# Hand-ordered drain of the attention and cross-score pipeline on the tensor, scalar and vector engines

A Trainium2 kernel in raw Bass, reviewed for correctness before it was run.

## The reference

~~~python
import numpy as np
import jax
import jax.numpy as jnp
def _softmax(x, axis=-1):
    return jax.nn.softmax(x, axis=axis)
def _gelu(x):
    return jax.nn.gelu(x, approximate=True)
def _silu(x):
    return jax.nn.silu(x)
def _sigmoid(x):
    return jax.nn.sigmoid(x)
def _layernorm(x, axis=-1, eps=1e-05):
    m = jnp.mean(x, axis=axis, keepdims=True)
    v = jnp.var(x, axis=axis, keepdims=True)
    return (x - m) / jnp.sqrt(v + eps)
def _scatter_add(tgt, idx, src, axis=0):
    return tgt.at[idx].add(src)
def _segment_sum(src, seg, n):
    return jax.ops.segment_sum(src, seg, n)
kernel_name = 'mk_decoder_postln_d1_seqx_r8_d3d1ed'
def setup_inputs(seed: int=0):
    np.random.seed(seed)
    _w = jnp.asarray
    def _rec_inputs():
        import jax
        import jax.numpy as jnp
        _rk = jax.random.key(seed)
        x = 7.22e-05 + 1 * jax.random.normal(jax.random.fold_in(_rk, 1), (64, 64, 256), jnp.float32)
        _lenS = 64 - jax.random.randint(jax.random.fold_in(_rk, 7), (64,), 0, max(1, 64 // 4) + 1, jnp.int32)
        _lenS2 = 64 - jax.random.randint(jax.random.fold_in(_rk, 8), (64,), 0, max(1, 64 // 4) + 1, jnp.int32)
        _ctx_2048P = jax.random.normal(jax.random.fold_in(_rk, 11), (64, 16, 256), jnp.float32)
        _ctx_2048c = jax.random.dirichlet(jax.random.fold_in(_rk, 511), 0.3 * jnp.ones((16,), jnp.float32), (64, 64))
        _ctx_2048t = jnp.einsum('bsk,bkd->bsd', _ctx_2048c, _ctx_2048P)
        _ctx_2048t = _ctx_2048t * jax.lax.rsqrt(jnp.mean(jnp.square(_ctx_2048t)) + 1e-12) * 0.953939
        ctx_2048 = 4.13588e-05 + 0.999923 * (_ctx_2048t + 0.3 * jax.random.normal(jax.random.fold_in(_rk, 611), (64, 64, 256), jnp.float32))
        return (x, ctx_2048)
    x, ctx_2048 = _rec_inputs()
    def _L0_attn_setup():
        import jax, jax.numpy as jnp
        import numpy as np
        B, S, D, H = (2, 256, 256, 16)
        HD = D // H
        NEG = jnp.float32(-1000000000.0)
        key = jax.random.key(seed)
        ks = jax.random.split(key, 6)
        slopes = np.array([2 ** (-8.0 * (i + 1) / H) for i in range(H)], dtype=np.float32)
        return {'hidden_states': jax.random.normal(ks[0], (B, S, D), jnp.float32), 'qkv_w': jax.random.normal(ks[1], (3 * D, D), jnp.float32) * (1.0 / np.sqrt(D)), 'qkv_b': jax.random.normal(ks[2], (3 * D,), jnp.float32) * 0.01, 'out_w': jax.random.normal(ks[3], (D, D), jnp.float32) * (1.0 / np.sqrt(D)), 'out_b': jax.random.normal(ks[4], (D,), jnp.float32) * 0.01, 'alibi_slopes': jnp.asarray(slopes)}
    _L0_attn_all = _L0_attn_setup()
    _L0_attn_in = {k: v for k, v in _L0_attn_all.items() if k in ('qkv_w', 'qkv_b', 'out_w', 'out_b', 'alibi_slopes')}
    del _L0_attn_all
    def _L0_xattn_setup():
        import jax, jax.numpy as jnp
        import numpy as np
        B, S, DIM, HD = (4, 128, 256, 128)
        H = DIM // HD
        GN_EPS = 0.001
        def _decay_masks(n_heads, seq_len):
            gam = 1.0 - 2.0 ** (-5.0 - jnp.arange(n_heads, dtype=jnp.float32))
            idx = jnp.arange(seq_len, dtype=jnp.float32)
            expo = idx[None, :] - idx[:, None]
            D = jnp.where(expo[None, :, :] <= 0, gam[:, None, None] ** expo[None, :, :], 0.0)
            return D / jnp.sqrt(D.sum(axis=-1))[:, None, :]
        key = jax.random.key(seed)
        ks = jax.random.split(key, 8)
        x = jax.random.normal(ks[0], (B, S, DIM), dtype=jnp.float32)
        k = jax.random.normal(ks[1], (B, S, DIM), dtype=jnp.float32)
        v = jax.random.normal(ks[2], (B, S, DIM), dtype=jnp.float32)
        Wh = jax.random.normal(ks[3], (H, HD, HD), dtype=jnp.float32) / np.sqrt(HD)
        wg_w = jax.random.normal(ks[4], (DIM, DIM), dtype=jnp.float32) / np.sqrt(DIM)
        wo_w = jax.random.normal(ks[5], (DIM, DIM), dtype=jnp.float32) / np.sqrt(DIM)
        gn_gamma = jnp.ones((DIM,), dtype=jnp.float32)
        gn_beta = jnp.zeros((DIM,), dtype=jnp.float32)
        return {'x': x, 'k': k, 'v': v, 'Wh': Wh, 'wg_w': wg_w, 'wo_w': wo_w, 'gn_gamma': gn_gamma, 'gn_beta': gn_beta}
    _L0_xattn_all = _L0_xattn_setup()
    _L0_xattn_in = {k: v for k, v in _L0_xattn_all.items() if k in ('Wh', 'wg_w', 'wo_w', 'gn_gamma', 'gn_beta')}
    del _L0_xattn_all
    def _L0_ffn_setup():
        import jax, jax.numpy as jnp
        import numpy as np
        B, S, H = (2, 64, 256)
        E, I, K = (64, 176, 6)
        NS = 2
        SH_I = I * NS
        key = jax.random.key(seed)
        ks = jax.random.split(key, 6)
        s = 0.02
        return {'hidden_states': jax.random.normal(ks[0], (B, S, H), jnp.float32), 'gate_w': jax.random.normal(ks[1], (E, H), jnp.float32) * s, 'experts_w1': jax.random.normal(ks[2], (E, I, H), jnp.float32) * s, 'experts_w2': jax.random.normal(ks[3], (E, H, I), jnp.float32) * s, 'shared_gate_up': jax.random.normal(ks[4], (2 * SH_I, H), jnp.float32) * s, 'shared_down': jax.random.normal(ks[5], (H, SH_I), jnp.float32) * s}
    _L0_ffn_all = _L0_ffn_setup()
    _L0_ffn_in = {k: v for k, v in _L0_ffn_all.items() if k in ('gate_w', 'experts_w1', 'experts_w2', 'shared_gate_up', 'shared_down')}
    del _L0_ffn_all
    return {'x': x, 'ctx_2048': ctx_2048, 'L0_attn_qkv_w': _L0_attn_in['qkv_w'], 'L0_attn_qkv_b': _L0_attn_in['qkv_b'], 'L0_attn_out_w': _L0_attn_in['out_w'], 'L0_attn_out_b': _L0_attn_in['out_b'], 'L0_attn_alibi_slopes': _L0_attn_in['alibi_slopes'], 'L0_xattn_Wh': _L0_xattn_in['Wh'], 'L0_xattn_wg_w': _L0_xattn_in['wg_w'], 'L0_xattn_wo_w': _L0_xattn_in['wo_w'], 'L0_xattn_gn_gamma': _L0_xattn_in['gn_gamma'], 'L0_xattn_gn_beta': _L0_xattn_in['gn_beta'], 'L0_ffn_gate_w': _L0_ffn_in['gate_w'], 'L0_ffn_experts_w1': _L0_ffn_in['experts_w1'], 'L0_ffn_experts_w2': _L0_ffn_in['experts_w2'], 'L0_ffn_shared_gate_up': _L0_ffn_in['shared_gate_up'], 'L0_ffn_shared_down': _L0_ffn_in['shared_down']}
def reference(x, ctx_2048, L0_attn_qkv_w, L0_attn_qkv_b, L0_attn_out_w, L0_attn_out_b, L0_attn_alibi_slopes, L0_xattn_Wh, L0_xattn_wg_w, L0_xattn_wo_w, L0_xattn_gn_gamma, L0_xattn_gn_beta, L0_ffn_gate_w, L0_ffn_experts_w1, L0_ffn_experts_w2, L0_ffn_shared_gate_up, L0_ffn_shared_down):
    import jax
    import jax.numpy as jnp
    def _L0_attn_ref(hidden_states, qkv_w, qkv_b, out_w, out_b, alibi_slopes):
        import jax, jax.numpy as jnp
        import numpy as np
        B, S, D, H = (2, 256, 256, 16)
        HD = D // H
        NEG = jnp.float32(-1000000000.0)
        b, s, d = hidden_states.shape
        qkv = hidden_states @ qkv_w.T + qkv_b
        q, k, v = jnp.split(qkv, 3, axis=-1)
        q = q.reshape(b, s, H, HD)
        k = k.reshape(b, s, H, HD)
        v = v.reshape(b, s, H, HD)
        scale = 1.0 / np.sqrt(HD)
        scores = jnp.einsum('bqhd,bkhd->bhqk', q, k) * scale
        pos = jnp.arange(s)
        rel = (pos[None, :] - pos[:, None]).astype(jnp.float32)
        bias = alibi_slopes[:, None, None] * rel
        causal = pos[None, :] <= pos[:, None]
        scores = jnp.where(causal[None, None], scores + bias[None], NEG)
        attn = jax.nn.softmax(scores, axis=-1)
        out = jnp.einsum('bhqk,bkhd->bqhd', attn, v).reshape(b, s, d)
        out = out @ out_w.T + out_b
        return out
    def _L0_xattn_ref(x, k, v, Wh, wg_w, wo_w, gn_gamma, gn_beta):
        import jax, jax.numpy as jnp
        import numpy as np
        B, S, DIM, HD = (4, 128, 256, 128)
        H = DIM // HD
        GN_EPS = 0.001
        def _decay_masks(n_heads, seq_len):
            gam = 1.0 - 2.0 ** (-5.0 - jnp.arange(n_heads, dtype=jnp.float32))
            idx = jnp.arange(seq_len, dtype=jnp.float32)
            expo = idx[None, :] - idx[:, None]
            D = jnp.where(expo[None, :, :] <= 0, gam[:, None, None] ** expo[None, :, :], 0.0)
            return D / jnp.sqrt(D.sum(axis=-1))[:, None, :]
        b, s, dim = x.shape
        h, hd, _ = Wh.shape
        xh = x.reshape(b, s, h, hd)
        kh = k.reshape(b, s, h, hd)
        vh = v.reshape(b, s, h, hd)
        Q = jnp.einsum('bshd,hde->bshe', xh, Wh)
        K = jnp.einsum('bshd,hde->bshe', kh, Wh)
        V = jnp.einsum('bshd,hde->bshe', vh, Wh)
        scores = jnp.einsum('bshe,bthe->bhst', Q, K) / jnp.sqrt(jnp.float32(hd))
        Dn = _decay_masks(h, s)
        masked = scores * Dn[None, :, :, :]
        A = jnp.maximum(jnp.abs(masked.sum(axis=0)), 1.0)
        O = jnp.einsum('hst,bthe->bshe', A, V).reshape(b, s, dim)
        mu = O.mean(axis=-1, keepdims=True)
        var = O.var(axis=-1, keepdims=True)
        Y = (O - mu) / jnp.sqrt(var + GN_EPS) * gn_gamma + gn_beta
        W = jax.nn.relu(x @ wg_w)
        return W * Y @ wo_w
    def _L0_ffn_ref(hidden_states, gate_w, experts_w1, experts_w2, shared_gate_up, shared_down):
        import jax, jax.numpy as jnp
        import numpy as np
        B, S, H = (2, 64, 256)
        E, I, K = (64, 176, 6)
        NS = 2
        SH_I = I * NS
        orig_shape = hidden_states.shape
        x = hidden_states.reshape(-1, orig_shape[-1])
        router_logits = x @ gate_w.T
        probs = jax.nn.softmax(router_logits, axis=-1)
        topk_w, topk_idx = jax.lax.top_k(probs, K)
        topk_w = topk_w / jnp.sum(topk_w, axis=-1, keepdims=True)
        combine = jnp.sum(jax.nn.one_hot(topk_idx, E, dtype=x.dtype) * topk_w[..., None], axis=1)
        h = jax.nn.silu(jnp.einsum('th,eih->tei', x, experts_w1))
        y = jnp.einsum('tei,ehi->teh', h, experts_w2)
        routed_out = jnp.einsum('teh,te->th', y, combine)
        gu = x @ shared_gate_up.T
        g, u = jnp.split(gu, 2, axis=-1)
        shared_out = jax.nn.silu(g) * u @ shared_down.T
        return (routed_out + shared_out).reshape(orig_shape)
    x = _layernorm(x + _L0_attn_ref(x, L0_attn_qkv_w, L0_attn_qkv_b, L0_attn_out_w, L0_attn_out_b, L0_attn_alibi_slopes), axis=-1)
    x = _layernorm(x + _L0_xattn_ref(x, ctx_2048, ctx_2048, L0_xattn_Wh, L0_xattn_wg_w, L0_xattn_wo_w, L0_xattn_gn_gamma, L0_xattn_gn_beta), axis=-1)
    x = _layernorm(x + _L0_ffn_ref(x, L0_ffn_gate_w, L0_ffn_experts_w1, L0_ffn_experts_w2, L0_ffn_shared_gate_up, L0_ffn_shared_down), axis=-1)
    return x
_drawn_inputs = setup_inputs
def setup_inputs(seed=0):
    import zlib
    import numpy as np
    out = dict(_drawn_inputs(seed))
    spreads = {'L0_xattn_gn_gamma': (1.0, 0.2), 'L0_xattn_gn_beta': (0.0, 0.1)}
    factors = {'L0_attn_qkv_b': 4.73,
     'L0_attn_out_b': 6.032,
     'L0_ffn_gate_w': 3.251,
     'L0_ffn_experts_w1': 3.101,
     'L0_ffn_experts_w2': 3.077,
     'L0_ffn_shared_gate_up': 2.843,
     'L0_ffn_shared_down': 2.843}
    for name, (base, spread) in spreads.items():
        noise = np.random.default_rng([zlib.crc32(name.encode()), seed]).standard_normal(out[name].shape)
        drawn = base * np.exp(spread * noise) if base else spread * noise
        out[name] = jnp.asarray(drawn.astype(out[name].dtype))
    for name, factor in factors.items():
        out[name] = (out[name] * factor).astype(out[name].dtype)
    return out
~~~

## The kernel before

This version passed the check below.

Parts that the change does not touch are left out, as marked.

~~~python
from contextlib import ExitStack
import math
import numpy as np
import concourse.bass as bass
from concourse import mybir
F32 = mybir.dt.float32
BF16 = mybir.dt.bfloat16
I32 = mybir.dt.int32
U32 = mybir.dt.uint32
ACT = mybir.ActivationFunctionType
ALU = mybir.AluOpType
AX = mybir.AxisListType.X
P = 128
B, S, D = 64, 64, 256
T = B * S
NT = T // P
H, HD = 16, 16
VD = HD + 1
RH = 2
E, I, K = 64, 176, 6
IC = I // 2
SH = 2 * I
SC = 3
SE = (0, P, SH - P)
BLOCKS = T * K // P + E
FILL = 4
BW = BLOCKS + 8
WS1, WS2 = 4, 8
ROW = D + 3 * K
ON_PE = 4
NOWHERE = 1 << 20
SPARE = BLOCKS - 1
HUGE = 3e38
CHOSEN = 1 << 16
ORD = NT + 1
ORDER = [8 * m + 2 * g + par for g in range(4) for m in range(2) for par in range(2)]
LN_EPS, GN_EPS = 1e-5, 1e-3
PAGE = ("need", "start", "filled", "beyond", "taken", "base", "place", "moved", "kept", "top")
PER_TILE = {"pt_ready": 2, "pt_evac": 2, "w1_copied": 4, "w2_copied": 4, "h_ready": 2, "gu_ready": 2, "uplace_done": 2, "page_steps": len(PAGE)}
IM = 128
IR = I - IM
IQ = 64
W1 = 2 * (IM + IQ)
UW = W1 + 2 * D
QUAD_CREDIT = {"ux_evac": 4, "silu_done": 5, "y_evac": 6}
CREDIT = 6
def decoder_layer(nc, a, out):
    listd = nc.dram_tensor("expert_rows", ((BLOCKS + 1) * P, ROW), F32, kind="Internal").ap()
    yd = nc.dram_tensor("expert_results", (T * K, D), F32, kind="Internal").ap()
    with ExitStack() as ctx:
        def sb(name, shape, dt=F32):
            return ctx.enter_context(nc.sbuf_tensor(name, shape, dt))
        sems = {}
        def sem(name):
            if name not in sems:
                sems[name] = ctx.enter_context(nc.semaphore(name))
# ... lines 57 to 66 left out
        def credit(eng, *names):
            for name in names:
                eng.sem_inc(sem(name), QUAD_CREDIT.get(name, CREDIT) * PER_TILE.get(name, 1))
        def drain(lags, ways, since, until=None):
            deep = -(-max(l for l, _ in lags) // ways) * ways
            for s in range(NT + since, NT + (deep if until is None else until)):
                for l, f in lags:
                    if 0 <= s - l < NT:
                        f((s - l) // ways, (s - l) % ways)
        def tiles(eng, lags, ways=2, until=None, ahead=0):
            deep = max(ahead, -(-max(l for l, _ in lags) // ways) * ways)
            for s in range(deep):
# ... lines 79 to 81 left out
            with eng.Fori(0, (NT - deep) // ways) as i:
                for r in range(ways):
                    for l, f in lags:
                        f(i + (deep + r - l) // ways, (r - l) % ways)
            drain(lags, ways, 0, until)
        def but_last(f):
            def stage(k, u):
                if not (isinstance(k, int) and 2 * k + u == NT - 1):
                    f(k, u)
            return stage
        def expert_of(group, v):
            return (group & (E - 1)) + ((group >> (4 + 2 * v)) & 3) if v else group & (E - 1)
# ... lines 94 to 283 left out
        uplace_s = [sb(f"uplace_s{u}", [P, 4, 2]) for u in range(2)]
        uweight = [sb(f"uweight{u}", [P, 4]) for u in range(2)]
        udest = [sb(f"udest{u}", [P, 4], I32) for u in range(2)]
        y6_flat = xtall[:].rearrange("p t c n -> p (t c n)")[:, 0:4 * K * D].rearrange("p (b n) -> p b n", b=4)
        y6 = [y6_flat[:, b, :].rearrange("p (k n) -> p k n", k=K) for b in range(4)]
        psum = ctx.enter_context(nc.psum_tensor("psum", [P, 8, 512], F32))
        def bank(i, n=2):
            return psum[:, i, 0:n * P].rearrange("p (c n) -> p c n", c=n)
        ps_q, ps_k = ([psum[:, 0, (2 * m + i) * P:(2 * m + i + 1) * P] for m in range(2)] for i in range(2))
        ps_s = psum[:, 1:5, 0:4 * S]
        ps_r = psum[:, 1, D:2 * D]
        ps_pt = bank(5, 4)
        ps_o = psum[:, 6, 0:H * VD]
        ps_v, ps_ot = bank(7, 4)[:, 0:2, :], bank(7, 4)[:, 2:4, :]
        ps_a = psum[:, 2, D:D + RH * S].rearrange("p (h s) -> p h s", h=RH)
        ps_bt, ps_bm = (psum[:, i, D:2 * D].rearrange("p (c n) -> p c n", c=2) for i in (3, 4))
        ps_ad = psum[:, 5, 0:RH * S].rearrange("p (h s) -> p h s", h=RH)
        ps_z, ps_w = bank(0), psum[:, 0, D:2 * D].rearrange("p (c n) -> p c n", c=2)
        ps_co, ps_ct, ps_cr, ps_sd = psum[:, 1, 0:D], bank(2), psum[:, 3, 0:D], psum[:, 3, D:2 * D]
        ps_lg, ps_before, ps_total = (psum[:, 4, i * E:(i + 1) * E] for i in range(3))
        ps_x2t, ps_g, ps_u = bank(5), bank(6, SC), bank(7, SC)
        ps_taken = psum[0:E, 4, 0:NT]
        ps_start, ps_cum, ps_exp = psum[0:E, 5, 0:E], psum[0:E, 5, E:2 * E + 1], psum[:, 4, E:E + BW]
        ps_page, ps_first, ps_order = psum[0:ORD, 1, 0:BW], psum[0:ORD, 2, 0:BW], psum[0:E, 0, 0:BW]
        ps_ux = psum[:, 0:2, :]
        ps_hm, ps_hr = psum[:, 2, :], psum[:, 3, 0:2 * P]
        ps_uy = psum[:, 4:8, 0:D]
        ps_sum = [psum[:, i, 0:D] for i in range(4)]
        block = ctx.enter_context(nc.Block())
        def rows(t):
            return bass.ds(t * P, P)
        def slot(buf, t):
            names = "bcd"[:len(buf.shape) - 2]
            spaced = " ".join(names)
            return buf[:, bass.ds(t, 1)].rearrange(f"p a {spaced} -> p (a {names[0]}) {' '.join(names[1:])}")
        def load(eng, dst, src, name):
            eng.dma_start(dst, src).then_inc(sem(name), 16)
        def ld(name, k, u, n=1):
            return sem(f"{name}{u}"), 16 * n * (k + 1)
        def stored(name, k, u):
            return sem(f"{name}{u}"), 16 * (k + 1)
        def prime(eng, *names):
            for name in names:
                n = primed[0]
                primed[0] += 1
                eng.dma_start(junk[0:1, n:n + 1], a["ident"][0:1, n:n + 1]).then_inc(sem(name), 16)
        def rows_landed(k, u):
            return sem(f"scatter{u}"), 16 * K * (k + 1)
        def two(stage):
            return lambda k, u: stage(2 * k + u // 2, u % 2)
        primed = [0]
        late_consts = [(t_[:], src) for name, (t_, src) in consts.items()
                       if name not in qkv_consts + bias_consts + first_consts]
        late_consts += [(sdn[:, 0:2, :], a["sdn_t"][0:2 * P, :].rearrange("(c p) n -> p c n", p=P)),
                        (sdn[3 * P - SH:, 2, :], a["sdn_t"][2 * P:, :])]
        n_qkv, n_bias, n_first, n_late = (16 * len(x) for x in (qkv_consts, bias_consts, first_consts, late_consts))
        def load_consts(eng, name, wanted):
            for c in wanted:
                eng.dma_start(consts[c][0][:], consts[c][1]).then_inc(sem(name), 16)
        def settle(eng):
            eng.sem_inc(sem("waits_passed"), 1)
        @block.sync
        def _(sp):
            load_consts(sp, "qkv_consts", qkv_consts[0:1])
            for t in range(2):
                load(sp, xt[t][:], a["x_t"][:, t * P:(t + 1) * P].rearrange("(c p) n -> p c n", p=P), f"xt_ld{t}")
            load_consts(sp, "first_consts", first_consts)
            sp.wait_ge(sem("zeroed"), 4)
            def load_a(k, u):
                t = 2 * k + u
                sp.wait_ge(*ev("xnb_done", t - 2))
                load(sp, xn[u][:], a["x"][rows(2 * k + u), :], f"xn_ld{u}")
            def fill(k, u):
                for i in range(2):
                    sp.dma_start(listd[bass.ds((2 * (2 * k + u) + i) * FILL * P, FILL * P), :]
                                 .rearrange("(h p) n -> p h n", p=P), zeros[:]).then_inc(sem("filled"), 16)
                if isinstance(k, int) and 2 <= 2 * k + u < 6:
                    for dst, src in late_consts[2 * k + u - 2::4]:
                        sp.dma_start(dst, src).then_inc(sem("late_consts"), 16)
            def load_b(k, u):
                t = 2 * k + u
                sp.wait_ge(*ev("a_added", t - 2))
                load(sp, cbt[u][:], a["ctx_t"][:, bass.ds(t * P, P)].rearrange("(c p) n -> p c n", p=P), f"cbt_ld{u}")
            tiles(sp, [(6, load_b), (0, load_a), (0, fill)])
            def load_c(k, u):
                t = 4 * k + u
                sp.wait_ge(*ev("zw_ready", t - 4))
                load(sp, cn[u], a["ctx"][rows(t), :], f"cn_ld{u}")
            sp.wait_ge(*ev("s_ready", NT - 1))
            tiles(sp, [(0, load_c)], ways=4)
            prime(sp, "out_st0", "out_st1", "out_st2", "out_st3")
            sp.wait_ge(*ev("zw_ready", NT - 1))
            def load_up(e, i):
                sp.dma_start(ring1[:, i, :], a["w_experts"][bass.ds(e, 1), :, 0:W1].rearrange("a p n -> (a p) n"))\
                  .then_inc(sem("w1_ld"), 16)
            def load_down(e, i):
                sp.dma_start(ring2[:, i, :], a["w_experts"][bass.ds(e, 1), :, W1:UW].rearrange("a p n -> (a p) n"))\
# ... lines 381 to 419 left out
        def _(pe):
# ... lines 421 to 424 left out
            pe.wait_ge(sem("qkv_consts"), n_qkv)
            def project_v(k, u):
                t = 2 * k + u
                pe.wait_ge(*ev("v_evac", t - 1))
                pe.wait_ge(*ev("ot_evac", t - 3))
                if isinstance(t, int) and t == 1:
                    pe.wait_ge(sem("first_consts"), n_first)
# ... lines 432 to 440 left out
                q.then_inc(sem("v_ready"), 1)
            def project_qk(k, u):
                t = 2 * k + u
                pe.wait_ge(*ld("xt_ld", k, u))
                pe.wait_ge(*ev("q_evac", t - 1))
                for m in range(2):
                    for ps, first_col in ((ps_q, 0), (ps_k, D)):
# ... lines 448 to 451 left out
                q.then_inc(sem("qk_ready"), 1)
            def prob_transpose(h):
                def stage(k, u):
                    t = 2 * k + u
                    if h == 0:
                        pe.wait_ge(*ev("exp_done", t))
                    pe.wait_ge(*half("pt_evac", t + h - 1, 1 - h))
                    for g in range(4):
                        g2 = 4 * h + g
                        q = pe.transpose(ps_pt[:, g, :], prob[u][:, 2 * g2:2 * g2 + 2, :]
                                         .rearrange("p a s -> p (a s)"), ident[:])
                    q.then_inc(sem("pt_ready"), 1)
                return stage
            def out_project(k, u):
                t = 2 * k + u
                pe.wait_ge(*ev("ot_evac", t))
                pe.wait_ge(*clipped("s_read", t + 2))
                pe.wait_ge(*ev("ln1_sum", t - 1))
                for c in range(2):
                    q = pe.matmul(ps_r, ot[u][:, c, :], wout[:, c, :], start=c == 0, stop=c == 1)
                q.then_inc(sem("r_ready"), 1)
            def scores(k, u):
                t = 2 * k + u
                pe.wait_ge(*ev("q_evac", t))
                pe.wait_ge(*ev("s_read", t - 1))
                pe.wait_ge(*ev("xbt_evac", t - 5))
                pe.wait_ge(*ev("mxt_evac", t - 6))
                if not isinstance(t, int) or t > 6:
                    pe.wait_ge(*ev("a_kept", t - 7))
# ... lines 481 to 487 left out
                q.then_inc(sem("s_ready"), 1)
            def out_transpose(k, u):
                t = 2 * k + u
                pe.wait_ge(*ev("o_norm", t))
                pe.wait_ge(*clipped("v_evac", t + 2))
                for c in range(2):
                    q = pe.transpose(ps_ot[:, c, :], on[u][:, c * P:(c + 1) * P], ident[:])
                q.then_inc(sem("ot_ready"), 1)
            def attend(k, u):
                t = 2 * k + u
                pe.wait_ge(*ev("pt_evac", t))
                pe.wait_ge(*ev("v_evac", t))
                pe.wait_ge(*ev("o_norm", t - 1))
                for g in range(8):
                    for b in range(2):
                        q = pe.matmul(ps_o[b * S:(b + 1) * S, 2 * VD * g:2 * VD * (g + 1)],
                                      pt[u][:, g, b * S:(b + 1) * S], vbd[u][:, b, 2 * VD * g:2 * VD * (g + 1)],
                                      start=True, stop=True)
                q.then_inc(sem("o_ready"), 1)
            def b_transpose(k, u):
                t = 2 * k + u
                pe.wait_ge(*ev("ln1_done", t))
                pe.wait_ge(*clipped("s_read", t + 4))
                pe.wait_ge(*ev("xbt_evac", t - 1))
                for c in range(2):
                    q = pe.transpose(ps_bt[:, c, :], xb[u][:, c * P:(c + 1) * P], ident[:])
                q.then_inc(sem("xbt_ready"), 1)
            def b_mix(k, u):
                t = 2 * k + u
                pe.wait_ge(*ev("xbt_evac", t))
                pe.wait_ge(*ev("mxt_evac", t - 1))
                if isinstance(t, int) and t == 0:
                    pe.wait_ge(sem("m2_done"), 1)
                for h in range(RH):
                    q = pe.matmul(ps_bm[:, h, :], m2[:, h, :], slot(xtall, t)[:, h, :], start=True, stop=True)
                q.then_inc(sem("mxt_ready"), 1)
            def b_scores(k, u):
                t = 2 * k + u
                pe.wait_ge(*ev("mxt_evac", t))
                pe.wait_ge(*ld("cbt_ld", k, u))
                pe.wait_ge(*clipped("s_read", t + 6))
                pe.wait_ge(*ev("a_kept", t - 1))
                for h in range(RH):
                    for b in range(2):
                        own = slice(b * S, (b + 1) * S)
                        q = pe.matmul(ps_a[own, h, :], cbt[u][:, h, own], mxt[u][:, h, own], start=True, stop=True)
                q.then_inc(sem("a_added"), 1)
            tiles(pe, [(1, project_v), (8, b_scores), (6, b_transpose), (7, b_mix), (2, prob_transpose(0)), (4, out_project),
                       (1, scores), (2, prob_transpose(1)), (3, out_transpose), (0, project_qk), (2, attend)])
            pe.wait_ge(*ev("ln1_sum", NT - 1))
            pe.wait_ge(sem("late_consts"), n_late)
            pe.wait_ge(*ev("a_kept", NT - 1))
            for h in range(RH):
                q = pe.matmul(ps_ad[:, h, :], pair[:], adiag[:, h, :], start=True, stop=True)
            q.then_inc(sem("ad_ready"), 1)
            pe.wait_ge(sem("abd_done"), 2)
            def c_z_gate(k, u):
                t = 4 * k + u
                pe.wait_ge(*ld("cn_ld", k, u))
                pe.wait_ge(*ev("w_evac", t - 1))
                for h in range(RH):
                    q = pe.matmul(ps_z[:, h, :], cn[u][:, h * P:(h + 1) * P], abd[:, h, :], start=True, stop=True)
                for m in range(2):
                    for c in range(2):
                        q = pe.matmul(ps_w[:, m, :], wg[:, c, m * P:(m + 1) * P], slot(xtall, t)[:, c, :],
                                      start=c == 0, stop=c == 1)
                q.then_inc(sem("zw_ready"), 1)
            def c_out(k, u):
                t = 2 * k + u
                pe.wait_ge(*ev("z_evac", t))
                pe.wait_ge(*ev("gn_done", t - 1))
                for h in range(RH):
                    q = pe.matmul(ps_co[:, h * P:(h + 1) * P], zt[u][:, h, :], wh[:, h, :], start=True, stop=True)
                q.then_inc(sem("co_ready"), 1)
            def c_transpose(k, u):
                t = 2 * k + u
                pe.wait_ge(*ev("gn_done", t))
                pe.wait_ge(*ev("yt_done", t - 1))
                for c in range(2):
                    q = pe.transpose(ps_ct[:, c, :], ln["gn", u][5][:, c * P:(c + 1) * P], ident[:])
                q.then_inc(sem("ct_ready"), 1)
            def c_project(k, u):
                t = 2 * k + u
                pe.wait_ge(*ev("gt_done", t))
                pe.wait_ge(*ev("xsh_done", t - 4))
                for c in range(2):
                    q = pe.matmul(ps_cr, gt[u][:, c, :], wo[:, c, :], start=c == 0, stop=c == 1)
                q.then_inc(sem("cr_ready"), 1)
            def x2_transpose(k, u):
                t = 4 * k + u
                pe.wait_ge(*ev("ln2_done", t))
                pe.wait_ge(*ev("x2t_evac", t - 1))
                for c in range(2):
                    q = pe.transpose(ps_x2t[:, c, :], row[u][:, c * P:(c + 1) * P], ident[:])
                q.then_inc(sem("x2t_ready"), 1)
            def router(k, u):
                t = 2 * k + u
# ... lines 585 to 595 left out
            def shared_up(g):
                ps = (ps_g, ps_u)[g]
                def stage(k, u):
                    t = 2 * k + u
                    if g == 0:
# ... lines 601 to 609 left out
                    q.then_inc(sem("gu_ready"), 1)
                return stage
            def shared_down(k, u):
                t = 2 * k + u
# ... lines 614 to 619 left out
            tiles(pe, [(0, c_z_gate), (4, two(ranks)), (2, two(c_project)), (3, x2_transpose), (0, two(c_out)),
                       (1, two(c_transpose)), (3, two(router)), (4, two(but_last(shared_up(0)))), (5, two(shared_down)),
                       (4, two(but_last(shared_up(1))))], 4, until=4)
            pe.wait_ge(*paged("kept", NT - 1))
            pe.matmul(ps_taken, kept_pages[:], ident[:, 0:NT], start=True, stop=True).then_inc(sem("taken_ready"), 1)
# ... lines 625 to 690 left out
        def _(act):
            load_consts(act, "qkv_consts", qkv_consts[1:])
            load_consts(act, "bias_consts", bias_consts)
            act.preload_act_table(ACT.Exp)
            credit(act, "v_evac", "ln1_done", "gn_done", "ln2_done", "ln3_done", "q_evac", "exp_done", "pt_evac", "ot_evac", "xbt_evac", "z_evac", "w_evac", "yt_done",
                   "x2t_evac", "lg_evac", "ntop_done", "above_done", "tope_done", "th_done",
                   "silu_done", "y_evac", "pair_root")
# ... lines 698 to 706 left out
            def norm_apply(name, t, u, src, dst=None):
                act.wait_ge(*ev(name + "_rstd", t))
                _, _, _, _, rs, y = ln[name, u]
                act.activation(y[:] if dst is None else dst, src, ACT.Identity, bias=shift[name, u][1][:],
                               scale=rs[:]).then_inc(sem(name + "_done"), 1)
            def apply1(k, u):
                act.wait_ge(*ev("xb_kept", 2 * k + u - 2))
                act.wait_ge(*ev("xbt_ready", 2 * k + u - 2))
                norm_apply("ln1", 2 * k + u, u, ln["ln1", u][0][:], xb[u][:])
            def q_evac(k, u):
                t = 2 * k + u
                act.wait_ge(*ev("k_evac", t))
                act.wait_ge(*ev("s_ready", t - 2))
                for m in range(2):
                    q = act.activation(qt[u][:, m, :], ps_q[m], ACT.Identity, bias=bqs[:, m:m + 1], scale=float(HD) ** -0.5)
                q.then_inc(sem("q_evac"), 1)
            def exps(k, u):
                t = 2 * k + u
                act.wait_ge(*ev("centred", t))
                act.activation(prob[u][:], prob[u][:], ACT.Exp).then_inc(sem("exp_done"), 1)
            def pt_evac(h):
                def stage(k, u):
                    t = 2 * k + u
                    if h == 0:
                        act.wait_ge(*ev("o_ready", t - 2))
                    act.wait_ge(*half("pt_ready", t, h))
                    act.activation(pt[u][:, 4 * h:4 * h + 4, :], ps_pt, ACT.Copy).then_inc(sem("pt_evac"), 1)
                return stage
            def v_evac(k, u):
                t = 2 * k + u
                act.wait_ge(*ev("v_ready", t))
                act.wait_ge(*ev("o_ready", t - 2))
                if isinstance(t, int) and t == 1:
                    act.wait_ge(sem("first_consts"), n_first)
                    act.wait_ge(sem("m2_ready"), 1)
                    act.activation(m2[:], ps_ot, ACT.Copy).then_inc(sem("m2_done"), 1)
                for par in range(2):
                    own = slice(par * S, (par + 1) * S)
                    q = act.activation(vbd[u][own].rearrange("p b (g a d) -> p b g a d", a=2, d=VD)[:, :, :, par, 0:HD],
                                       ps_v[own].rearrange("p b (g d) -> p b g d", d=HD), ACT.Copy)
                q.then_inc(sem("v_evac"), 1)
            def ot_evac(k, u):
                t = 2 * k + u
                act.wait_ge(*ev("ot_ready", t))
                act.wait_ge(*ev("r_ready", t - 2))
                for c in range(2):
                    q = act.activation(ot[u][:, c, :], ps_ot[:, c, :], ACT.Identity, bias=bv[:, c:c + 1])
                q.then_inc(sem("ot_evac"), 1)
            def xbt_evac(k, u):
                t = 2 * k + u
                act.wait_ge(*ev("xbt_ready", t))
                act.activation(slot(xtall, t), ps_bt, ACT.Copy).then_inc(sem("xbt_evac"), 1)
            tiles(act, [(3, exps), (2, v_evac), (2, q_evac), (7, xbt_evac), (3, pt_evac(0)), (0, load_xt), (6, apply1),
                        (3, pt_evac(1)), (4, ot_evac)])
            act.wait_ge(sem("late_consts"), n_late)
            def z_evac(k, u):
                t = 2 * k + u
                act.wait_ge(*ev("zw_ready", t))
                act.wait_ge(*ev("co_ready", t - 2))
                act.activation(zt[u][:], ps_z, ACT.Copy).then_inc(sem("z_evac"), 1)
            def w_evac(k, u):
                t = 2 * k + u
                act.wait_ge(*ev("zw_ready", t))
                act.wait_ge(*ev("gt_done", t - 2))
                act.activation(wt[u][:], ps_w, ACT.Relu).then_inc(sem("w_evac"), 1)
            def pair_sqrt(t, u):
                act.wait_ge(*clipped("gn_ve", t))
                act.wait_ge(*ev("ln2_ve", t - 2))
                act.wait_ge(*ev("pair_rstd", t - 2))
                act.activation(pair_rt[u][:], pair_ve[u][:], ACT.Sqrt).then_inc(sem("pair_root"), 1)
            def pair_root(k, u):
                pair_sqrt(2 * k + u, u)
            def group_apply(k, u):
                t = 2 * k + u
                act.wait_ge(*ev("ct_ready", t - 2))
                act.wait_ge(*ev("pair_done", t))
                act.activation(ln["gn", u][5][:], ps_co, ACT.Identity, bias=pair_sh[u][:, 0:1],
                               scale=pair_rs[u][:, 0:1]).then_inc(sem("gn_done"), 1)
            def apply2(k, u):
                t = 4 * k + u
                if isinstance(t, int) and t >= NT - 2:
                    pair_sqrt(t + 2, u % 2)
                if not isinstance(k, int) or k > 0:
                    act.wait_ge(*rows_landed(k - 1, u))
                act.wait_ge(*ev("xsh_done", t - 4))
                act.activation(row[u][:, D + K:D + 2 * K], slot(places, t), ACT.Copy)
                act.wait_ge(*ev("pair_done", t + 2))
                own = u % 2
                act.activation(row[u][:, 0:D], ln["ln2", u % 2][0][:], ACT.Identity, bias=pair_sh[own][:, 1:2],
                               scale=pair_rs[own][:, 1:2]).then_inc(sem("ln2_done"), 1)
            def scale_shift(k, u):
                t = 2 * k + u
                act.wait_ge(*ev("ct_ready", t))
                act.wait_ge(*ev("gt_done", t - 2))
                for c in range(2):
                    q = act.activation(yt[u][:, c, :], ps_ct[:, c, :], ACT.Identity, bias=beta[:, c:c + 1],
                                       scale=gamma[:, c:c + 1])
                q.then_inc(sem("yt_done"), 1)
            def x2t_evac(k, u):
                t = 2 * k + u
                act.wait_ge(*ev("x2t_ready", t))
                act.wait_ge(*ev("gu_ready", t - 2))
# ... lines 809 to 886 left out
        def _(pool):
# ... lines 888 to 897 left out
            def rstd(name, col, ways=2):
                def stage(k, u):
                    t = ways * k + u
                    _, _, mv, ve, rs, _ = ln[name, u]
# ... lines 902 to 909 left out
                    pool.tensor_tensor(sh_[:], nm[:], rs[:], ALU.mult).then_inc(sem(name + "_rstd"), 1)
                return stage
            def add_bias(k, u):
                t = 2 * k + u
# ... lines 914 to 948 left out
        def _(dve):
# ... lines 950 to 959 left out
            dve.memset(sdn[0:32, 2, :], 0.0).then_inc(sem("zeroed"), 1)
            credit(dve, "k_evac", "s_read", "max_done", "centred", "rinv_done", "o_norm", "ln1_sum",
                   "ln1_stat", "ln1_mv", "mxt_evac", "gn_stat", "gn_mv", "gt_done",
                   "ln2_sum", "ln2_stat", "ln2_mv", "top_done", "topi_done",
                   "gn_ve", "ln2_ve", "gn_nm", "ln2_nm", "pair_rstd", "pair_done", "topm_done", "rest_done", "mask_done", "page_steps",
# ... lines 965 to 978 left out
            def norm_mean(name, t, u, ways=2):
# ... lines 980 to 983 left out
                dve.bn_aggr(mv[:], st[:]).then_inc(sem(name + "_mv"), 1)
            def o_inverse(k, u):
                t = 2 * k + u
                dve.wait_ge(*ev("o_ready", t))
                dve.wait_ge(*ev("o_norm", t - 2))
                dve.reciprocal(rinv[u][:], ps_o.rearrange("p (h d) -> p h d", d=VD)[:, :, HD]).then_inc(sem("rinv_done"), 1)
            def o_norm(k, u):
                t = 2 * k + u
                dve.wait_ge(*ev("rinv_done", t))
                dve.wait_ge(*ev("ot_ready", t - 2))
                dve.tensor_tensor(on[u][:].rearrange("p (h d) -> p h d", h=H),
                                  ps_o.rearrange("p (h d) -> p h d", d=VD)[:, :, 0:HD],
                                  rinv[u][:].unsqueeze(2).to_broadcast([P, H, HD]), ALU.mult)\
                   .then_inc(sem("o_norm"), 1)
            def k_evac(k, u):
                t = 2 * k + u
                dve.wait_ge(*ev("qk_ready", t))
                dve.wait_ge(*ev("s_ready", t - 2))
                for m in range(2):
                    q = dve.scalar_tensor_tensor(kt[u][:, m, :, :], ps_k[m].unsqueeze(1).to_broadcast([P, 2, P]),
                                                 bqk[:, 2 + m:3 + m], kpar[:].unsqueeze(2).to_broadcast([P, 2, P]),
                                                 ALU.add, ALU.mult)
                q.then_inc(sem("k_evac"), 1)
            def residual1(k, u):
                t = 2 * k + u
                dve.wait_ge(*ev("r_ready", t))
                dve.wait_ge(*ev("xnb_done", t))
                dve.wait_ge(*ev("ln1_done", t - 2))
                dve.tensor_tensor(ln["ln1", u][0][:], ps_r, xnb[u][:], ALU.add).then_inc(sem("ln1_sum"), 1)
            def sums1(k, u):
                t = 2 * k + u
                dve.wait_ge(*ev("ln1_sum", t))
                norm_sums("ln1", t, u, ln["ln1", u][0][:])
            def mean1(k, u):
                norm_mean("ln1", 2 * k + u, u)
            def softmax(k, u):
                t = 2 * k + u
                dve.wait_ge(*ev("s_ready", t))
                dve.wait_ge(*ev("pt_ready", t - 2))
                dve.tensor_tensor(prob[u][:].rearrange("p (g r) s -> p g (r s)", g=4), ps_s,
                                  bias[:].rearrange("p (g r) s -> p g (r s)", g=4), ALU.add)\
                   .then_inc(sem("s_read"), 1)
                dve.wait_ge(*ev("s_read", t))
                dve.tensor_reduce(mx[u][:], prob[u][:], AX, ALU.max).then_inc(sem("max_done"), 1)
                dve.wait_ge(*ev("max_done", t))
                dve.tensor_tensor(prob[u][:], prob[u][:], mx[u][:].unsqueeze(2).to_broadcast([P, H, S]),
                                  ALU.subtract).then_inc(sem("centred"), 1)
            def keep_x1(k, u):
                t = 2 * k + u
                dve.wait_ge(*ev("ln1_done", t))
                dve.tensor_copy(slot(xall, t), xb[u][:]).then_inc(sem("xb_kept"), 1)
            def mxt_evac(k, u):
                t = 2 * k + u
                dve.wait_ge(*ev("mxt_ready", t))
                dve.wait_ge(*ev("a_added", t - 2))
                dve.tensor_copy(mxt[u][:], ps_bm).then_inc(sem("mxt_evac"), 1)
            def keep_a(k, u):
                t = 2 * k + u
                dve.wait_ge(*ev("a_added", t))
                dve.wait_ge(*ev("a_kept", t - 1))
                if isinstance(t, int) and t == 0:
                    dve.memset(adiag[:], 0.0).then_inc(sem("bias_done"), 1)
                    dve.wait_ge(sem("bias_done"), 2)
                dve.tensor_tensor(adiag[:], adiag[:], ps_a, ALU.add).then_inc(sem("a_kept"), 1)
            tiles(dve, [(1, softmax), (0, k_evac), (4, residual1), (2, o_inverse), (7, keep_a), (4, sums1), (2, o_norm), (6, mxt_evac),
                        (4, mean1), (6, keep_x1)])
            dve.wait_ge(sem("late_consts"), n_late)
            dve.wait_ge(sem("ad_ready"), 1)
            dve.tensor_tensor(araw[:], ps_ad, decay[:], ALU.mult).then_inc(sem("araw_done"), 1)
            dve.wait_ge(sem("araw_done"), 1)
            dve.tensor_scalar(afloor[:], araw[:], 1.0, None, ALU.max).then_inc(sem("araw_done"), 1)
            dve.wait_ge(sem("araw_done"), 2)
            for b in range(2):
                half_ = slice(b * S, (b + 1) * S)
                dve.scalar_tensor_tensor(abd[half_, :, half_], araw[half_, :, :], -1.0, afloor[half_, :, :],
                                         ALU.mult, ALU.max)\
                   .then_inc(sem("abd_done"), 1)
            dve.wait_ge(sem("first_consts"), n_first)
            dve.scalar_tensor_tensor(tri[:], ident[:], float(CHOSEN), tri_f[:], ALU.mult, ALU.add).then_inc(sem("zeroed"), 1)
            dve.memset(fill[:], 0.0)
            dve.memset(kept_pages[:], 0.0)
            dve.memset(ones_f[:], 1.0)
            for u in range(2):
                dve.memset(lg[u][:, E:E + 2], HUGE)
                dve.memset(topm[u][:, K:8], HUGE)
                dve.memset(pair_ve[u][:], 1.0)
                dve.memset(pair_nm[u][:], 0.0)
            dve.memset(pages[1][:], float((E - 1) * P))
            dve.tensor_scalar(current[:], iota_e[:, 0:E], float(P), None, ALU.mult).then_inc(sem("pages_begun"), 1)
            dve.wait_ge(sem("pages_begun"), 1)
            dve.wait_ge(sem("zeroed"), 5)
            def pair_in(name, col, ahead):
                def stage(k, u):
                    t = 4 * k + u
                    own = (u + ahead) % 2
                    mv = ln[name, u % 2][2]
                    dve.wait_ge(*ev(name + "_mv", t))
                    dve.wait_ge(*ev("pair_root", t + ahead - 2))
                    dve.tensor_scalar(pair_ve[own][:, col:col + 1], mv[:, 1:2], (GN_EPS, LN_EPS)[col], None, ALU.add)\
                       .then_inc(sem(name + "_ve"), 1)
                    dve.wait_ge(*ev("pair_done", t + ahead - 2))
                    dve.tensor_scalar(pair_nm[own][:, col:col + 1], mv[:, 0:1], -1.0, None, ALU.mult)\
                       .then_inc(sem(name + "_nm"), 1)
                return stage
            def pair_inverse(t, u):
                dve.wait_ge(*ev("pair_root", t))
                dve.wait_ge(*clipped("gn_done", t - 2))
                dve.wait_ge(*ev("ln2_done", t - 4))
                dve.reciprocal(pair_rs[u][:], pair_rt[u][:]).then_inc(sem("pair_rstd"), 1)
            def pair_rstd(k, u):
                pair_inverse(4 * k + u, u % 2)
            def pair_product(t, u):
                dve.wait_ge(*clipped("gn_nm", t))
                dve.wait_ge(*ev("ln2_nm", t - 2))
# ... lines 1098 to 1217 left out
            tiles(dve, [(1, pair_rstd), (6, add_shared), (1, pair_shift), (5, two(shared_gate)), (4, two(page_offsets)),
# ... lines 1219 to 1223 left out
                        (3, two(top6_only)), (3, two(top6_index)), (3, two(top6_out)), (1, two(gated)),
                        (3, two(top6_mask))], 4, until=4)
            steps = [0]
            def done(q):
# ... lines 1228 to 1359 left out
def _shape_constants():
# ... lines 1361 to 1367 left out
    dec_t = np.tile(dec.transpose(2, 0, 1), (2, 1, 1))
# ... lines 1369 to 1382 left out
def kernel(x, ctx_2048, L0_attn_qkv_w, L0_attn_qkv_b, L0_attn_out_w, L0_attn_out_b, L0_attn_alibi_slopes,
# ... lines 1384 to 1419 left out
    aps = {n: nc.dram_tensor("in_" + n, v.shape, F32, kind="ExternalInput").ap() for n, v in arrays.items()}
    out = nc.dram_tensor("out_rows", (T, D), F32, kind="ExternalOutput").ap()
# ... lines 1422 to 1425 left out
~~~

## The change

The first pipeline of the decoder layer ends with a regular drain, in which every engine steps through the remaining stages in its steady-state order. This version stops the regular drain early on three engines (`until=0` on PE and DVE, `until=1` on ACT). It then issues the remaining stage calls one by one through a new helper `at(stage, t)`, in an order meant to shorten the critical path to the last `a_kept`. The stages, their waits and their increments are unchanged.

~~~diff
--- before.py
+++ after.py
@@ -328,8 +328,10 @@
                 primed[0] += 1
                 eng.dma_start(junk[0:1, n:n + 1], a["ident"][0:1, n:n + 1]).then_inc(sem(name), 16)
         def rows_landed(k, u):
             return sem(f"scatter{u}"), 16 * K * (k + 1)
+        def at(stage, t):
+            stage(t // 2, t % 2)
         def two(stage):
             return lambda k, u: stage(2 * k + u // 2, u % 2)
         primed = [0]
         late_consts = [(t_[:], src) for name, (t_, src) in consts.items()
@@ -532,9 +534,45 @@
                         own = slice(b * S, (b + 1) * S)
                         q = pe.matmul(ps_a[own, h, :], cbt[u][:, h, own], mxt[u][:, h, own], start=True, stop=True)
                 q.then_inc(sem("a_added"), 1)
             tiles(pe, [(1, project_v), (8, b_scores), (6, b_transpose), (7, b_mix), (2, prob_transpose(0)), (4, out_project),
-                       (1, scores), (2, prob_transpose(1)), (3, out_transpose), (0, project_qk), (2, attend)])
+                       (1, scores), (2, prob_transpose(1)), (3, out_transpose), (0, project_qk), (2, attend)], until=0)
+            at(project_v, NT - 1)
+            at(b_scores, NT - 8)
+            at(b_transpose, NT - 6)
+            at(b_mix, NT - 7)
+            at(scores, NT - 1)
+            at(prob_transpose(0), NT - 2)
+            at(out_transpose, NT - 3)
+            at(prob_transpose(1), NT - 2)
+            at(out_project, NT - 4)
+            at(attend, NT - 2)
+            at(b_scores, NT - 7)
+            at(b_transpose, NT - 5)
+            at(b_mix, NT - 6)
+            at(prob_transpose(0), NT - 1)
+            at(out_transpose, NT - 2)
+            at(out_project, NT - 3)
+            at(prob_transpose(1), NT - 1)
+            at(out_project, NT - 2)
+            at(attend, NT - 1)
+            at(b_scores, NT - 6)
+            at(b_transpose, NT - 4)
+            at(b_mix, NT - 5)
+            at(out_transpose, NT - 1)
+            at(b_scores, NT - 5)
+            at(out_project, NT - 1)
+            at(b_transpose, NT - 3)
+            at(b_mix, NT - 4)
+            at(b_transpose, NT - 2)
+            at(b_scores, NT - 4)
+            at(b_mix, NT - 3)
+            at(b_scores, NT - 3)
+            at(b_mix, NT - 2)
+            at(b_transpose, NT - 1)
+            at(b_scores, NT - 2)
+            at(b_mix, NT - 1)
+            at(b_scores, NT - 1)
             pe.wait_ge(*ev("ln1_sum", NT - 1))
             pe.wait_ge(sem("late_consts"), n_late)
             pe.wait_ge(*ev("a_kept", NT - 1))
             for h in range(RH):
@@ -756,9 +794,31 @@
                 t = 2 * k + u
                 act.wait_ge(*ev("xbt_ready", t))
                 act.activation(slot(xtall, t), ps_bt, ACT.Copy).then_inc(sem("xbt_evac"), 1)
             tiles(act, [(3, exps), (2, v_evac), (2, q_evac), (7, xbt_evac), (3, pt_evac(0)), (0, load_xt), (6, apply1),
-                        (3, pt_evac(1)), (4, ot_evac)])
+                        (3, pt_evac(1)), (4, ot_evac)], until=1)
+            at(exps, NT - 2)
+            at(q_evac, NT - 1)
+            at(v_evac, NT - 1)
+            at(pt_evac(0), NT - 2)
+            at(xbt_evac, NT - 6)
+            at(pt_evac(1), NT - 2)
+            at(apply1, NT - 5)
+            at(ot_evac, NT - 3)
+            at(exps, NT - 1)
+            at(xbt_evac, NT - 5)
+            at(pt_evac(0), NT - 1)
+            at(ot_evac, NT - 2)
+            at(pt_evac(1), NT - 1)
+            at(apply1, NT - 4)
+            at(apply1, NT - 3)
+            at(xbt_evac, NT - 4)
+            at(ot_evac, NT - 1)
+            at(apply1, NT - 2)
+            at(xbt_evac, NT - 3)
+            at(xbt_evac, NT - 2)
+            at(apply1, NT - 1)
+            at(xbt_evac, NT - 1)
             act.wait_ge(sem("late_consts"), n_late)
             def z_evac(k, u):
                 t = 2 * k + u
                 act.wait_ge(*ev("zw_ready", t))
@@ -1045,9 +1105,45 @@
                     dve.memset(adiag[:], 0.0).then_inc(sem("bias_done"), 1)
                     dve.wait_ge(sem("bias_done"), 2)
                 dve.tensor_tensor(adiag[:], adiag[:], ps_a, ALU.add).then_inc(sem("a_kept"), 1)
             tiles(dve, [(1, softmax), (0, k_evac), (4, residual1), (2, o_inverse), (7, keep_a), (4, sums1), (2, o_norm), (6, mxt_evac),
-                        (4, mean1), (6, keep_x1)])
+                        (4, mean1), (6, keep_x1)], until=0)
+            at(softmax, NT - 1)
+            at(residual1, NT - 4)
+            at(sums1, NT - 4)
+            at(o_inverse, NT - 2)
+            at(o_norm, NT - 2)
+            at(mean1, NT - 4)
+            at(keep_a, NT - 7)
+            at(mxt_evac, NT - 6)
+            at(keep_x1, NT - 6)
+            at(keep_x1, NT - 5)
+            at(residual1, NT - 3)
+            at(sums1, NT - 3)
+            at(mean1, NT - 3)
+            at(residual1, NT - 2)
+            at(sums1, NT - 2)
+            at(mean1, NT - 2)
+            at(o_inverse, NT - 1)
+            at(o_norm, NT - 1)
+            at(keep_x1, NT - 4)
+            at(keep_a, NT - 6)
+            at(mxt_evac, NT - 5)
+            at(keep_x1, NT - 3)
+            at(keep_a, NT - 5)
+            at(residual1, NT - 1)
+            at(sums1, NT - 1)
+            at(mean1, NT - 1)
+            at(mxt_evac, NT - 4)
+            at(keep_a, NT - 4)
+            at(mxt_evac, NT - 3)
+            at(keep_x1, NT - 2)
+            at(keep_a, NT - 3)
+            at(mxt_evac, NT - 2)
+            at(keep_x1, NT - 1)
+            at(keep_a, NT - 2)
+            at(mxt_evac, NT - 1)
+            at(keep_a, NT - 1)
             dve.wait_ge(sem("late_consts"), n_late)
             dve.wait_ge(sem("ad_ready"), 1)
             dve.tensor_tensor(araw[:], ps_ad, decay[:], ALU.mult).then_inc(sem("araw_done"), 1)
             dve.wait_ge(sem("araw_done"), 1)
~~~

## The check

The check is the build for the chip, then a run in the instruction-level simulator with its race detector on. The run must end, and the outputs must be finite and agree with the reference within bounds. The ways it can end:

A. it passes
B. a data race: two accesses to the same memory (SBUF, PSUM or DRAM) that nothing orders, a PSUM bank conflict among them
C. a semaphore race: a wait that different increments can meet, or an increment or clear that is not ordered with a wait and can change what the wait sees
D. deadlock or hang: instructions wait on each other for ever, whether the build finds the cycle, the simulator stops, or the run times out
E. NaN or inf turns up in an output or on the way
F. wrong values: finite, but they differ from the reference by more than the check allows
G. a read of memory that was never written or still holds another tile's data, or an access out of bounds
H. the build refuses the kernel: no space, an operand or instruction that the hardware rules do not allow, or a check of the builder such as low-precision accumulation
I. the chip stops the program with an error

## The review, before the run

**Coverage.** NT is 32. The regular steps run through s = 31 on PE and DVE, and through s = 32 on ACT.
- A PE or DVE stage of lag l owes tiles 32-l to 31. On PE this gives eight `b_scores`, seven `b_mix`, six `b_transpose`, four `out_project`, three `out_transpose`, two each of both `prob_transpose` halves and `attend`, and one each of `project_v` and `scores`. All are listed once, in ascending order.
- ACT owes six `xbt_evac`, five `apply1`, three `ot_evac`, two each of `exps` and both `pt_evac` halves, and one each of `q_evac` and `v_evac`. All are present.
- DVE owes seven `keep_a`, six each of `mxt_evac` and `keep_x1`, four each of `residual1`, `sums1` and `mean1`, two each of `o_inverse` and `o_norm`, and one `softmax`. All are present.
- `at` gives `t // 2, t % 2`, the same split as `drain` with ways = 2, so buffers and final semaphore totals match.

With the counts right, the risk is order: each engine blocks at its first unmet wait.

**PE against ACT around `scores(31)`.** PE's tail starts `project_v(31)`, `b_scores(24)`, `b_transpose(26)`, `b_mix(25)`, `scores(31)`, `prob_transpose(0)(30)`. The old step 32 issued `prob_transpose(0)` before `scores`. `scores` contains `pe.wait_ge(*ev("xbt_evac", t - 5))`, so `scores(31)` needs `xbt_evac(26)`.

ACT's regular part ends at step 32 with `xbt_evac(25)`. Its tail then runs `exps(30)`, `q_evac(31)`, `v_evac(31)`, `pt_evac(0)(30)`, `xbt_evac(26)`. The old list had `xbt_evac` ahead of `pt_evac(0)`. `pt_evac(0)(30)` waits `half("pt_ready", t, h)`, the first half of tile 30. Only `prob_transpose(0)(30)` posts it, and the PE loop ended at tile 29.

The cycle is therefore:
- PE stands at `scores(31)` until ACT has done `xbt_evac(26)`.
- ACT stands at `pt_evac(0)(30)`, ahead of `xbt_evac(26)`, until PE has done `prob_transpose(0)(30)`.
- PE has that transpose behind `scores(31)`.

The definitions of `ev` and `half` are not shown. If a credit of 6 stands for six earlier tiles, `xbt_evac` holds 6 + 26 = 32 where 33 is needed. `pt_ready` holds 12 + 60 = 72 where 73 is needed. Credits cannot close the gap, because `b_mix(t)` uses `ev("xbt_evac", t)` as its true data wait. No other engine posts either semaphore.

The earlier waits do pass:
- `b_mix(25)` needs `xbt_evac(25)`, which ACT did in step 32.
- `mxt_evac(25)` and `a_kept(24)` come from DVE step 31 and follow PE calls ahead of `scores(31)`.
- `q_evac(31)` needs `k_evac(31)` from DVE step 31.
- `exps(30)` needs `centred(30)` from DVE step 31.
- `v_evac(31)` needs `v_ready(31)`, which is posted first in the PE tail.

So both engines reach the cycle. DVE then stops in `softmax(31)` on `s_ready(31)`.

**Bank 1, second suspicion.** `ps_s` covers banks 1 to 4, columns 0:256, and `ps_r` is bank 1, columns 256:512. `out_project(28)` now follows `scores(31)` but still waits only `clipped("s_read", t + 2)`, which is tile 30. Nothing visible orders its write with the DVE read of `ps_s` in `softmax(31)`. The Trainium skill's PSUM page counts two engines on one bank and quadrant as a collision even at different columns. This is a real hazard, but it lies behind the stuck `scores(31)` and is not reached.

**Found safe.**
- `b_scores(25)` and later clip to `s_read(31)`.
- `b_transpose(27)` clips to `s_read(31)`.
- `out_transpose(29)` waits `v_evac(31)`, which covers the shared bank 7.
- `b_transpose`, `b_mix` and `b_scores` each wait for the previous evacuation of their bank region.
- Shapes, dtypes and arithmetic are untouched.

**Least trusted place:** `at(scores, NT - 1)` before `at(prob_transpose(0), NT - 2)` on PE, together with `at(pt_evac(0), NT - 2)` before `at(xbt_evac, NT - 6)` on ACT. Restoring the old order of either pair breaks the cycle.

Chances: A 4%, B 7%, C 1%, D 85%, E 0.5%, F 1%, G 0.5%, H 0.5%, I 0.5%.

Forecast: D.

## The result

The version deadlocked.

~~~text
DeadlockException: Deadlock detected!
simulate(): machine quiescent with 9 timeline(s) still parked — deadlock:
  core 0 I-1757: parked on SemWait { wait: SyncWait { sync_type: semaphore, id: 160, ant_name: Some("xbt_evac"), wait_mode: sem_ge_imm, wait_value: Some(33), wait_reg: None }, receive_overhead_ns: 12 }
  core 0 I-201: parked on SemWait { wait: SyncWait { sync_type: semaphore, id: 110, ant_name: Some("a_added"), wait_mode: sem_ge_imm, wait_value: Some(32), wait_reg: None }, receive_overhead_ns: 0 }
  core 0 I-3484: parked on SemWait { wait: SyncWait { sync_type: semaphore, id: 138, ant_name: Some("pt_ready"), wait_mode: sem_ge_imm, wait_value: Some(73), wait_reg: None }, receive_overhead_ns: 8 }
  core 0 I-3486: parked on DeviceAcquire { device: Engine { engine: Activation, component: WAIT_STAGE }, role: OTHER, parts: DeviceParts { mask: 65535, mode: 0 } }
  core 0 I-3488: parked on DeviceAcquire { device: Engine { engine: Activation, component: WAIT_STAGE }, role: OTHER, parts: DeviceParts { mask: 65535, mode: 0 } }
  core 0 I-3491: parked on DeviceAcquire { device: Engine { engine: Activation, component: WAIT_STAGE }, role: OTHER, parts: DeviceParts { mask: 65535, mode: 0 } }
  core 0 I-4999: parked on SemWait { wait: SyncWait { sync_type: semaphore, id: 166, ant_name: Some("ln1_sum"), wait_mode: sem_ge_reg, wait_value: None, wait_reg: Some("Pool_tmp_4996") }, receive_overhead_ns: 35 }
  core 0 I-5779: parked on SemWait { wait: SyncWait { sync_type: semaphore, id: 113, ant_name: Some("s_ready"), wait_mode: sem_ge_imm, wait_value: Some(38), wait_reg: None }, receive_overhead_ns: 11 }
  core 0 I-8829: parked on DeviceAcquire { device: Engine { engine: Pool, component: WAIT_STAGE }, role: OTHER, parts: DeviceParts { mask: 65535, mode: 0 } }
  Core 0: ACT waits for PE, PE waits for ACT.
  The program has branches, so an instruction said to be still to come may never run.
  Core 0: ACT is stuck at I-3484 (Activation, kernel.py:771): pt_ready (Sem138) is 72 and must be >= 73. PE I-1779 (Matmult, kernel.py:463) would add 1, but comes 21 instructions after I-1757, where PE is stuck; 3 more instructions would add to it.
  Core 0: PE is stuck at I-1757 (EventSemaphore, just before kernel.py:486): xbt_evac (Sem160) is 32 and must be >= 33. ACT I-3486 (Activation, kernel.py:796) would add 1, but comes 1 instruction after I-3484, where ACT is stuck; 5 more instructions would add to it.
[cut]
~~~

## The repair

A later version passed the same check. Against the failing version:

~~~diff
--- before.py
+++ after.py
@@ -538,18 +538,19 @@
                        (1, scores), (2, prob_transpose(1)), (3, out_transpose), (0, project_qk), (2, attend)], until=0)
             at(project_v, NT - 1)
             at(b_scores, NT - 8)
             at(b_transpose, NT - 6)
             at(b_mix, NT - 7)
             at(scores, NT - 1)
             at(prob_transpose(0), NT - 2)
             at(out_transpose, NT - 3)
             at(prob_transpose(1), NT - 2)
+            pe.wait_ge(*ev("s_read", NT - 1))
             at(out_project, NT - 4)
             at(attend, NT - 2)
             at(b_scores, NT - 7)
             at(b_transpose, NT - 5)
             at(b_mix, NT - 6)
             at(prob_transpose(0), NT - 1)
             at(out_transpose, NT - 2)
             at(out_project, NT - 3)
             at(prob_transpose(1), NT - 1)
@@ -792,21 +793,21 @@
                 q.then_inc(sem("ot_evac"), 1)
             def xbt_evac(k, u):
                 t = 2 * k + u
                 act.wait_ge(*ev("xbt_ready", t))
                 act.activation(slot(xtall, t), ps_bt, ACT.Copy).then_inc(sem("xbt_evac"), 1)
             tiles(act, [(3, exps), (2, v_evac), (2, q_evac), (7, xbt_evac), (3, pt_evac(0)), (0, load_xt), (6, apply1),
                         (3, pt_evac(1)), (4, ot_evac)], until=1)
             at(exps, NT - 2)
             at(q_evac, NT - 1)
+            at(xbt_evac, NT - 6)
             at(v_evac, NT - 1)
             at(pt_evac(0), NT - 2)
-            at(xbt_evac, NT - 6)
             at(pt_evac(1), NT - 2)
             at(apply1, NT - 5)
             at(ot_evac, NT - 3)
             at(exps, NT - 1)
             at(xbt_evac, NT - 5)
             at(pt_evac(0), NT - 1)
             at(ot_evac, NT - 2)
             at(pt_evac(1), NT - 1)
             at(apply1, NT - 4)
~~~

## Which parts matter

Each of these was run through the same check:

- only the part of the repair at lines 547 to 547 (from `at(out_project, NT - 4)`) of the failing version: deadlocked, as before
- only the part of the repair at lines 801 to 803 (from `at(v_evac, NT - 1)`) of the failing version: failed with a data race ("PsumBankConflict: PSUM bank conflict (core 0): PE WRITE(psum) and the earlier DVE READ(psum) both use PSUM bank 1, partitions 0-31, and nothing orders them: the earlier instruction is DVE instruction #406 and engine PE is only synchronized with DVE instructions through #403. Two engines may not access one 2048-byte PSUM bank within the same 32-partition quadrant at the same time, reads included and whether or not their bytes overlap (here partitions 0-127 on DVE and 0-127 on PE): the bank is one single-ported RAM per partition and the hardware does not a")

## Why

**The lines.** On PE the new tail calls `at(scores, NT - 1)` directly before `at(prob_transpose(0), NT - 2)`. On ACT it calls `at(pt_evac(0), NT - 2)` directly before `at(xbt_evac, NT - 6)`. With NT = 32 these are tiles 31 and 30 on PE, and tiles 30 and 26 on ACT.

**Order in code.** PE: `scores(31)`, whose `pe.wait_ge(*ev("xbt_evac", t - 5))` asks for tile 26, stands before `prob_transpose(0)(30)`. ACT: `pt_evac(0)(30)`, whose `act.wait_ge(*half("pt_ready", t, h))` asks for the first half of tile 30, stands before `xbt_evac(26)`. So PE waits for an ACT instruction behind ACT's stop, and ACT waits for a PE instruction behind PE's stop.

**The numbers.** They fit a credit of 6 tiles on each semaphore.
- `xbt_evac`: tiles 0 to 25 are done, so 6 + 26 = 32, and tile 26 needs 33. The tool prints 32 and 33.
- `pt_ready` counts two per tile: 12 + 60 = 72 after tile 29, and the first half of tile 30 needs 73. The tool prints 72 and 73.
- Behind the missing PE increment come three more to `pt_ready`: the second half of tile 30 and both halves of 31. Behind the missing ACT increment come five more to `xbt_evac`: tiles 27 to 31. The tool gives the same 3 and 5.

**The rest follows.** DVE is parked on `s_ready` at 38 = 6 + 32, which is `softmax(31)` waiting for the stuck `scores(31)`. The `a_added` wait for 32 fits `load_b(27)`, which needs `b_scores(25)`; that call stands behind `scores(31)`. The Pool wait on `ln1_sum` is consistent, since DVE's `residual1(28)` stands behind `softmax(31)`; its trip is not counted here.

**How the change made it.** The old regular order had `prob_transpose(0)` before `scores` on PE and `xbt_evac` before `pt_evac(0)` on ACT. The change swapped both pairs at once.

**The repair has two parts with two jobs.**
- The ACT part moves `at(xbt_evac, NT - 6)` ahead of `v_evac(31)` and `pt_evac(0)(30)`. Its input is `xbt_ready(26)`, posted by `b_transpose(26)`, which stands before `scores(31)` on PE. The cycle is gone. With this part alone the check reported the bank conflict below and no deadlock, so it cures the cycle, though not the whole version.
- The PE part adds `pe.wait_ge(*ev("s_read", NT - 1))` before `at(out_project, NT - 4)`. Alone it deadlocks as before, because it stands after `scores(31)`. It removes a second fault that the deadlock hid. With only the ACT part, the run failed with a bank conflict on bank 1 between a PE write and a DVE read.

**The second fault.** `ps_r` is bank 1, columns 256 to 511; `ps_s` covers banks 1 to 4. `out_project(28)` waits on `s_read` only through `clipped("s_read", t + 2)`, which is tile 30. That was enough while it stood before `scores(31)`. Moved behind it, it can write while `softmax(31)` still reads. The new wait covers tile 31 and orders the two. From `out_project(29)` on, the clipped wait already names tile 31. So this line is a cure as well.

**Not settled.** The message does not name DVE #406; `softmax(31)` against `out_project(28)` is the pairing the code leaves open. Whether moving `xbt_evac(26)` only ahead of `pt_evac(0)(30)`, behind `v_evac(31)`, would do is not run. Nor is restoring the PE order of `prob_transpose(0)` and `scores` instead.

## On a chip

The circular wait would hang a chip too: the engines run separate in-order instruction streams that meet only at semaphores, and the Trainium skill's page on debugging hangs lists unsatisfiable semaphore waits as a cause; no chip run is shown. The bank 1 conflict behind it could also do harm once the cycle is gone, if the two accesses overlap in time, since the skill's PSUM page, which the review cites, reports wrong data and an error status for such pairs.

## The review in hindsight

The review was right, in letter and cause. The deciding step was to write out both tails as tile numbers and ask, at each engine's first unmet wait, where the needed increment stands in the other engine's code. It found `xbt_evac(26)` behind `pt_evac(0)(30)` on ACT and `prob_transpose(0)(30)` behind `scores(31)` on PE. It predicted 32 against 33 and 72 against 73, which the tool printed, and it predicted DVE's stop on `s_ready(31)`.

Its second suspicion also held. It said that `out_project(28)` "now follows `scores(31)` but still waits only `clipped("s_read", t + 2)`", and placed this behind the deadlock. The run of the ACT part alone then failed on PSUM bank 1.

One limit: "Restoring the old order of either pair breaks the cycle" is borne out by a run for the ACT pair only, and there by a move that also put `xbt_evac(26)` ahead of `v_evac(31)`. Breaking the cycle was also not enough to pass, which its bank 1 paragraph implies but that sentence does not say.

## What to carry to other kernels

When stage calls are reordered by hand on several in-order engines, complete counts prove nothing about order. For each call moved earlier, list its waits and check that the posting call on the other engine does not stand, directly or through a third engine, behind a wait for something the move has pushed later. Then recheck every wait that relied on the old order to protect a shared PSUM bank: here a wait for `s_read(30)` was enough only while `out_project(28)` stood before `scores(31)`. A deadlock can hide such a race, so removing the cycle does not finish the review.
